# Windowed rotary attention, top-k compressed attention and expert feed-forward over batched sequences

A Trainium2 kernel in raw Bass, and a series of changes to it. Each change is traced through the code, then its result is given.

The kernel takes the batch two sequences at a time, and `pipeline` interleaves `first` for pair i + 1 with the steps of `second` for pair i through the calls `side(k)`. Each engine runs its own instruction stream, and named semaphores, waited for at `count(i, per_pair, k)`, order one engine against another. The `link` chains do the same inside one engine: an instruction raises the link semaphore and the engine waits for it before going on. In each of two layers of `first`, VectorE writes the cosine term of the rotary product into `bufC`, GpSimd writes the sine term into `bufA`, and one of the two engines adds `bufA` into `bufC`. TensorE then transposes `bufC` in `turn_qk`, and the scores, the softmax and the product with the values follow.

## The inputs

The reference program's inputs, by name, type and shape:

~~~text
L0_attn_hidden_states: float32 [16, 256, 128]
L0_attn_qkv_w: float32 [384, 128]
L0_attn_q_norm_w: float32 [128]
L0_attn_k_norm_w: float32 [128]
L0_attn_lr_proj_w: float32 [12, 128]
L0_attn_lr_proj_b: float32 [12]
L0_attn_w0: float32 [4, 64, 32]
L0_attn_w1: float32 [4, 32, 64]
L0_attn_w2: float32 [4, 64, 32]
L0_ffn_wqkv: float32 [2, 128, 1536]
L0_ffn_q_scale: float32 [2, 64]
L0_ffn_k_scale: float32 [2, 64]
L0_ffn_wo: float32 [2, 512, 128]
L0_ffn_ln_g: float32 [2, 128]
L0_ffn_ln_b: float32 [2, 128]
L0_ffn_w1: float32 [2, 128, 682]
L0_ffn_b1: float32 [2, 682]
L0_ffn_w2: float32 [2, 341, 128]
L0_ffn_b2: float32 [2, 128]
L1_attn_Wq: float32 [128, 128]
L1_attn_bq: float32 [128]
L1_attn_Wk: float32 [128, 128]
L1_attn_bk: float32 [128]
L1_attn_Wv: float32 [128, 128]
L1_attn_bv: float32 [128]
L1_attn_Wo: float32 [128, 128]
L1_attn_bo: float32 [128]
L1_ffn_gate_w: float32 [8, 128]
L1_ffn_w1: float32 [8, 512, 128]
L1_ffn_b1: float32 [8, 512]
L1_ffn_w2: float32 [8, 128, 512]
L1_ffn_b2: float32 [8, 128]
~~~

## The kernel

This version passes the check below. Parts that the changes do not touch are left out, as marked.

~~~python
import math
from contextlib import ExitStack
import concourse.bass as bass
from concourse import mybir
F32 = mybir.dt.float32
BF16 = mybir.dt.bfloat16
U32 = mybir.dt.uint32
ALU = mybir.AluOpType
ACT = mybir.ActivationFunctionType
AX_X = mybir.AxisListType.X
P = 128
B, S, D = 16, 256, 128
TILES = S // P
SLOTS = 2
PAIRS = B // SLOTS
NT = SLOTS * TILES
NH, DH, DHID = 4, 32, 64
DEPTH, HEADS, DIM_HEAD, WINDOW = 2, 8, 64, 64
INNER = HEADS * DIM_HEAD
HID = int(D * 4 * 2 / 3)
CH = [(c * P, min(P, HID - c * P)) for c in range((HID + P - 1) // P)]
EXPERTS, HIDDEN = 8, 512
EC = HIDDEN // P
COMP, TOP_K = 4, 64
SC = S // COMP
BIG = 3.0e38
DVE_LINKS = (94, 96)
POOL_LINKS = (4, 8)
ACT_LINKS = (16, 2)
HEAD_STEPS, LAYER_STEPS = 7, 14
BLOCK = [HEAD_STEPS + LAYER_STEPS * l for l in range(DEPTH)]
STEPS = HEAD_STEPS + LAYER_STEPS * DEPTH + 1
L, M = BLOCK
ENTER, TURN_Y, PROJECT, SCORES, TURN_COMB, EXPERT_BIAS = 0, 1, 2, 3, 5, 6
UP = [4, L, L + 4, L + 7, L + 11, M, M + 4, M + 7]
DOWN = [6, L + 2, L + 5, L + 10, L + 13, M + 2, M + 5, M + 10]
ADD = [L, L + 3, L + 6, L + 11, M, M + 3, M + 6, M + 11]
TOP = [4, 5, L + 3, L + 4, L + 6, L + 7, L + 8, L + 9, L + 12, L + 13, M + 3, M + 4, M + 6, M + 7, M + 8, M + 9]
TOP_DONE = TOP[3::4]
SOFTMAX = [k + 1 for k in TOP_DONE]
COMBINE = [k + 2 for k in TOP_DONE]
P_TURN = [k + 3 for k in TOP_DONE]
ATTEND = [P_TURN[1] + 1, P_TURN[3] + 1]
ADD_ATTENTION = [k + 1 for k in ATTEND]
LN_EXP = "natural_log_exp_and_others"
LN_SCALE = 2.0 ** 16
def count(i, per_pair, k):
    return (i - 1) * per_pair + k + 1
def build(nc, x_d, out_d, w):
    ctx = ExitStack()
    with ctx:
        def sb(name, shape, dt=F32):
            return ctx.enter_context(nc.sbuf_tensor(name, shape, dt))
        def sem(name):
            return ctx.enter_context(nc.semaphore(name))
        ident = sb("ident", [P, P])
        identb = sb("identb", [P, P], BF16)
        bandb = sb("bandb", [P, TILES, P], BF16)
# ... lines 59 to 125 left out
        oT = bufA[:].rearrange("p (s t) a b -> p s (t a b)", s=SLOTS)[:, :, 0:4 * S].rearrange("p s (k n) -> p s k n", k=4)
        vmix = ge[:].rearrange("p s c n -> p s (c n)")[:, :, 0:INNER]
        x1 = sb("x1", [P, NT, P])
        yn = sb("yn", [P, NT, P])
# ... lines 130 to 146 left out
        a_qT = sb("a_qT", [P, SLOTS, S])
        a_kT = sb("a_kT", [P, SLOTS, S + SC])
        a_v = sb("a_v", [P, SLOTS, TILES, P])
        a_pT = sb("a_pT", [P, SLOTS, TILES, S])
        a_oT = sb("a_oT", [P, SLOTS, S])
        hbuf = sb("hbuf", [P, EC, NT * P])
        ps0 = ctx.enter_context(nc.psum_tensor("ps0", [P, 4, 512], F32))
        ps1 = ctx.enter_context(nc.psum_tensor("ps1", [P, 4, 512], F32))
        MOE_OUT, MISC = 2, 3
        loaded = [sem("tables_loaded"), sem("first_loaded"), sem("second_loaded")]
        x_loaded = sem("x_loaded")
        x_used = sem("x_used")
        stored = sem("stored")
        consts = sem("consts_ready")
        prep_a = sem("dve_prep")
        dlink = [sem("dve_link_first"), sem("dve_link_second")]
        plink = [sem("pool_link_first"), sem("pool_link_second")]
        alink = [sem("act_link_first"), sem("act_link_second")]
        start_link = sem("dve_link_start")
        act_start_link = sem("act_link_start")
        names = """xn_ready xnT_done h0_ready q0_done q0_sq qn0_ready qT0_done qT0_ready gu_done th_ready hid_ready o0_done
        qk_done qk_sq qn_ready u_ready r_ready s_ready s1_ready vmix_ready qkT_done qkT_ready v_done v_ready sim_done max_ready p_ready rl_ready pn_ready pn1_ready x1b_ready
        pT_done pT_ready oT_done oT_ready x1T_done h2_ready h2tok_done hn_ready hnT_done hnT_ready gate_done w1_done gelu_ready
        u2_ready x2T_done h1_ready x2T_ready x2_done x1_ready y_ready yTp_done yT_ready proj_done qk1_ready kc_ready logit_ready
        e_ready comb_ready combT_done combT_ready b2_done acc0_ready sc_done raw_ready top_ready cm_ready cmax_ready
        sp_ready ex_ready pw_ready pwT_done pwT_ready at_done at_ready wo_done out_ready h_done relu_done eo_done
        acc_done half_ready var_ready rstd_ready fwn_ready fwr_ready qkn_ready qkr_ready""".split()
        g = {n: sem(n) for n in names}
        block = ctx.enter_context(nc.Block())
        n_load = [0, 0, 0]
        @block.sync
        def _(sp):
            def load(dst, src, part=0):
                n_load[part] += 1
                sp.dma_start(dst, src).then_inc(loaded[part], 16)
            xv = x_d.rearrange("b (t p) d -> p (b t) d", p=P)
            ov = out_d.rearrange("b (t p) d -> p (b t) d", p=P)
            sp.dma_start(x0[:], xv[:, 0:NT, :]).then_inc(x_loaded, 16)
            sp.wait_ge(consts, 1)
            load(ident[:], w["ident"])
            load(band, w["band"].rearrange("t p n -> p t n"))
            load(causal[:], w["causal"])
            load(rot_cos, w["rot_cos"].rearrange("(t p) a n -> p t a n", p=P))
# ... lines 190 to 204 left out
            load(w1[:], w["w1"].rearrange("l p n -> p l n"), 1)
            for c, (o, n) in enumerate(CH):
                load(w2[0:n, :, c, :], w["w2"][:, o:o + n, :].rearrange("l p n -> p l n"), 1)
            for t, n in ((a_wq, "a_wq"), (a_wk, "a_wk"), (a_wv, "a_wv"), (a_wo, "a_wo"), (m_gate, "m_gate"),
# ... lines 209 to 231 left out
        def tok(t):
            return slice(t * P, (t + 1) * P)
        weight_readers = (nc.tensor, nc.vector)
        def pipeline(eng, first, second):
            first(1, lambda k: None, None)
            if eng in weight_readers:
                eng.wait_ge(loaded[2], 16 * n_load[2])
            with eng.Fori(1, PAIRS) as i:
                first(i + 1, lambda k: second(i, k, i + 1), i)
            for k in range(STEPS):
                second(PAIRS, k, None)
        @block.gpsimd
        def _(pool):
            def chain(part, per_pair):
                n = 0
                def link(i, ins):
                    nonlocal n
                    ins.then_inc(plink[part], 1)
                    pool.wait_ge(plink[part], count(i, per_pair, n % per_pair))
                    n += 1
                return link
            link0, link1 = chain(0, POOL_LINKS[0]), chain(1, POOL_LINKS[1])
            def first(i, side, before):
                for k in range(HEAD_STEPS):
                    side(k)
                for l in range(DEPTH):
                    step = BLOCK[l]
                    for j, (s, t) in enumerate(units):
                        pool.wait_ge(g["qn_ready"], count(i, 8, 4 * l + j))
                        for h in range(2):
                            src = bufB[:, j].rearrange("p (a h) n -> p a h n", a=2)[:, :, :, 32 * (1 - h):32 * (2 - h)]
                            dst = bufA[:, j].rearrange("p (a h) n -> p a h n", a=2)[:, :, :, 32 * h:32 * h + 32]
                            tab = tab_sin[:, l, t, :, 32 * h:32 * h + 32].unsqueeze(2).to_broadcast([P, 2, HEADS, 32])
                            last = nc.gpsimd.tensor_tensor(dst, src, tab, ALU.mult)
                        last.then_inc(g["r_ready"], 1)
                        if t == 0:
                            pool.wait_ge(g["r_ready"], count(i, 8, 4 * l + j))
                            pool.wait_ge(g["u_ready"], count(i, 8, 4 * l + j))
                            nc.gpsimd.tensor_tensor(bufC[:, j], bufC[:, j], bufA[:, j], ALU.add).then_inc(g["s_ready"], 1)
                    pool.wait_ge(g["r_ready"], count(i, 8, 4 * l + 3))
                    for s in slots:
                        pool.wait_ge(g["v_ready"], count(i, 8, 4 * l + 2 * s + 1))
                        pool.nop(nofuse=True)
                        link0(i, nc.gpsimd.tensor_copy(vmix[0:64, s, :], v[0:64, s, 1, :]))
                        pool.nop(nofuse=True)
                        nc.gpsimd.tensor_copy(vmix[64:128, s, :], v[64:128, s, 0, :]).then_inc(g["vmix_ready"], 1)
                        pool.wait_ge(g["vmix_ready"], count(i, 4, 2 * l + s))
                    for k in range(5):
                        side(step + k)
                    for j in (0, 2):
                        pool.wait_ge(g["rl_ready"], count(i, 8, 4 * l + j))
                        pv = bufB[:, j].rearrange("p a b -> p (a b)").rearrange("p (h n) -> p h n", h=HEADS)
                        nc.gpsimd.tensor_tensor(pv, pv, ssq[:, j, 0:8].unsqueeze(2).to_broadcast([P, HEADS, P]),
                                                ALU.mult).then_inc(g["pn_ready"], 1)
                    for k in range(5, LAYER_STEPS):
                        side(step + k)
                side(STEPS - 1)
            def second(i, k, after):
                if k == SCORES:
                    for j, (s, t) in enumerate(units):
                        pool.wait_ge(g["raw_ready"], count(i, NT, j))
                        pool.nop(nofuse=True)
                        if t == 1:
                            nc.gpsimd.tensor_copy(csc[:, j, 0:P], raw[:, j, 0:P])
                        nc.gpsimd.tensor_tensor(csc[:, j, tok(t)], raw[:, j, tok(t)], causal[:], ALU.add).then_inc(g["cm_ready"], 1)
                if k in TOP_DONE:
                    j = TOP_DONE.index(k)
                    pool.wait_ge(g["top_ready"], count(i, NT, j))
                    link1(i, nc.gpsimd.tensor_tensor(wrk[:, j], wrk[:, j], raw[:, j, 0:S], ALU.subtract))
                    pool.nop(nofuse=True)
                    link1(i, nc.gpsimd.tensor_scalar(wrk[:, j], wrk[:, j], 0.0, None, ALU.is_lt))
                    nc.gpsimd.tensor_tensor(wrk[:, j], wrk[:, j], raw[:, j, 0:S], ALU.mult).then_inc(g["sp_ready"], 1)
            pipeline(pool, first, second)
        @block.scalar
        def _(act):
            nc.scalar.preload_act_table_set(LN_EXP)
            n_link = [0, 0]
            def rsqrt(i, part, out, x, scale, bias, ready):
                n, per_pair = n_link[part], ACT_LINKS[part]
                nc.scalar.activation(out, x, ACT.Ln, scale=scale).then_inc(alink[part], 1)
                act.wait_ge(alink[part], count(i, per_pair, n % per_pair))
                n_link[part] += 1
                nc.scalar.activation(out, out, ACT.Exp, scale=-0.5, bias=bias).then_inc(ready, 1)
            def ln_root_of(i, part, k):
                s = k % 2
                act.wait_ge(g["var_ready"], count(i, 8, k))
                rsqrt(i, part, rstd[:, 2 * s:2 * s + 2], vareps[:, 2 * s:2 * s + 2], 1.0, 0.0, g["rstd_ready"])
            for s in slots:
                act.wait_ge(g["var_ready"], s + 1)
# ... lines 321 to 325 left out
            def first(i, side, before):
# ... lines 327 to 354 left out
                for l in range(DEPTH):
                    step = BLOCK[l]
                    def square(j):
                        t = j % 2
                        act.wait_ge(g["qk_done"], count(i, 8, 4 * l + j))
                        nc.scalar.activation(bufA[:, j].rearrange("p (a h) n -> p a (h n)", a=2),
                                             ps0[:, 2 * t:2 * t + 2, :], ACT.Square).then_inc(g["qk_sq"], 1)
                    def root(j):
                        act.wait_ge(g["qkn_ready"], count(i, 8, 4 * l + j))
                        rsqrt(i, 0, ssq[:, j], qk_n[:, j], LN_SCALE, ln_root[:], g["qkr_ready"])
                    def values(s):
                        for t in tiles:
                            act.wait_ge(g["v_done"], count(i, 8, 4 * l + 2 * s + t))
                            nc.scalar.copy(v[:, s, t, :], ps1[:, t, :]).then_inc(g["v_ready"], 1)
                    def turned(j):
                        s, t = units[j]
                        act.wait_ge(g["qkT_done"], count(i, 8, 4 * l + j))
                        nc.scalar.copy(qkT[:, s, :, tok(t)], ps0[:, 2 * t:2 * t + 2, :].rearrange("p a (b n) -> p (a b) n", n=P)
                                       ).then_inc(g["qkT_ready"], 1)
                    def turned_p(j):
                        t = j % 2
                        act.wait_ge(g["pT_done"], count(i, 8, 4 * l + j))
                        nc.scalar.copy(bufC[:, j].rearrange("p (a h) n -> p a (h n)", a=2), ps0[:, 2 * t:2 * t + 2, :]
                                       ).then_inc(g["pT_ready"], 1)
# ... lines 379 to 397 left out
                    for j, (s, t) in enumerate(units):
                        act.wait_ge(g["max_ready"], count(i, 8, 4 * l + j))
                        for h in range(HEADS):
                            last = nc.scalar.activation(
                                bufB[:, j].rearrange("p a b -> p (a b)")[:, h * P:(h + 1) * P],
                                ps0[:, 2 * t + h // 4, P * (h % 4):P * (h % 4) + P], ACT.Exp, scale=8.0,
                                bias=ssq[:, j, 8 + h:9 + h], accum_out=ssq[:, j, h:h + 1])
                        last.then_inc(g["p_ready"], 1)
                    side(step + 5)
                    turned_p(0)
# ... lines 408 to 492 left out
        def _(dve):
            def vt(out, a, b, op):
                return nc.vector.tensor_tensor(out, a, b, op)
            nc.vector.memset(fw_gate[:], 0.0)
# ... lines 497 to 502 left out
            def newton(link, y, x, t):
                link(nc.vector.scalar_tensor_tensor(t, y, -0.5, y, ALU.mult, ALU.mult))
                link(vt(t, t, x, ALU.mult))
                return nc.vector.scalar_tensor_tensor(y, t, 1.5, y, ALU.add, ALU.mult)
            def after_wait(op, *args, **kw):
                dve.nop(nofuse=True)
                return op(*args, **kw)
            def moments(link, s, src):
                for t in tiles:
                    last = nc.vector.bn_stats(stats[:, 2 * s + t, :], src(t))
                link(last)
                for t in tiles:
                    last = after_wait(nc.vector.bn_aggr, meanvar[:, 2 * s + t, :], stats[:, 2 * s + t, :])
                link(last)
                nc.vector.tensor_scalar(vareps[:, 2 * s:2 * s + 2], meanvar[:, 2 * s:2 * s + 2, 1], 1e-5, None, ALU.add
                                        ).then_inc(g["var_ready"], 1)
            def normalise(link, s, src, dst, ready):
                js = slice(2 * s, 2 * s + 2)
                link(newton(link, rstd[:, js], vareps[:, js], newt[:, js, 0]))
                for t in tiles:
                    j = 2 * s + t
                    last = nc.vector.tensor_scalar(dst[:, j], src(t), meanvar[:, j, 0:1], rstd[:, j:j + 1],
                                                   ALU.subtract, ALU.mult)
                last.then_inc(ready, 1)
            def start_chain():
                n = 0
                def link(ins):
                    nonlocal n
                    n += 1
                    ins.then_inc(start_link, 1)
                    dve.wait_ge(start_link, n)
                return link
# ... lines 535 to 552 left out
            dve.wait_ge(prep_a, 3)
            def chain(part, per_pair):
                n = 0
                def link(i, ins):
                    nonlocal n
                    ins.then_inc(dlink[part], 1)
                    dve.wait_ge(dlink[part], count(i, per_pair, n % per_pair))
                    n += 1
                def links():
                    return n
                return link, links
            link0, links0 = chain(0, DVE_LINKS[0])
            link1, links1 = chain(1, DVE_LINKS[1])
            def first(i, side, before):
                def link(ins):
                    link0(i, ins)
# ... lines 569 to 581 left out
                for s in slots:
# ... lines 583 to 590 left out
                    link(after_wait(nc.vector.reciprocal, hr0[:, js], hs0[:, js]))
                    link(vt(hr0[:, js], hr0[:, js], rrb, ALU.mult))
                    vt(q0s[:, js].rearrange("p t (h n) -> p (t h) n", h=NH), q0[:, js].rearrange("p t (h n) -> p (t h) n", h=NH),
                       hr0[:, js].rearrange("p t h -> p (t h)").unsqueeze(2).to_broadcast([P, 2 * NH, DH]), ALU.mult
                       ).then_inc(g["qn0_ready"], 1)
                side(2)
                for s in slots:
                    dve.wait_ge(g["th_ready"], count(i, 2, s))
                    for p in range(2):
                        last = nc.vector.scalar_tensor_tensor(th[:, s, p], th[:, s, p], 1.0, ps0[:, 2 * s + p, 0:S], ALU.add, ALU.mult)
                    link(last)
                    for p in range(2):
# ... lines 603 to 605 left out
                for s in slots:
                    dve.wait_ge(g["o0_done"], count(i, 2, s))
                    vt(res[:, 2 * s:2 * s + 2], ps0[:, 2 * s + 1, 0:S].rearrange("p (t n) -> p t n", t=2), x0[:, 2 * s:2 * s + 2],
                       ALU.add).then_inc(x_used, 1)
                for k in range(4, HEAD_STEPS):
                    side(k)
                for l in range(DEPTH):
                    step = BLOCK[l]
                    def squared_norms(j):
                        dve.wait_ge(g["qk_sq"], count(i, 8, 4 * l + j))
                        link(nc.vector.tensor_reduce(qk_n[:, j], bufA[:, j], AX_X, ALU.add))
                        nc.vector.tensor_scalar(qk_n[:, j], qk_n[:, j], 1e-24, None, ALU.max).then_inc(g["qkn_ready"], 1)
                    def unit_norms(j):
                        t = j % 2
                        dve.wait_ge(g["qkr_ready"], count(i, 8, 4 * l + j))
                        dve.wait_ge(g["qkn_ready"], count(i, 8, 4 * l + j))
                        link(newton(link, ssq[:, j], qk_n[:, j], newt[:, j]))
                        vt(bufB[:, j], ps0[:, 2 * t:2 * t + 2, :].rearrange("p a (h n) -> p (a h) n", n=DIM_HEAD),
                           ssq[:, j].unsqueeze(2).to_broadcast([P, 16, DIM_HEAD]), ALU.mult).then_inc(g["qn_ready"], 1)
                    def cos_part(j):
                        t = j % 2
                        dve.wait_ge(g["qn_ready"], count(i, 8, 4 * l + j))
                        vt(bufC[:, j].rearrange("p (a h) n -> p a h n", a=2), bufB[:, j].rearrange("p (a h) n -> p a h n", a=2),
                           tab_cos[:, l, t].unsqueeze(2).to_broadcast([P, 2, HEADS, DIM_HEAD]), ALU.mult
                           ).then_inc(g["u_ready"], 1)
                    def rotated(j):
                        dve.wait_ge(g["r_ready"], count(i, 8, 4 * l + j))
                        dve.wait_ge(g["u_ready"], count(i, 8, 4 * l + j))
                        vt(bufC[:, j], bufC[:, j], bufA[:, j], ALU.add).then_inc(g["s1_ready"], 1)
                    squared_norms(0)
                    squared_norms(1)
                    unit_norms(0)
                    cos_part(0)
                    side(step)
                    unit_norms(1)
                    squared_norms(2)
                    cos_part(1)
                    side(step + 1)
                    unit_norms(2)
                    squared_norms(3)
                    cos_part(2)
                    unit_norms(3)
                    rotated(1)
                    cos_part(3)
                    side(step + 2)
                    side(step + 3)
                    rotated(3)
                    side(step + 4)
                    def row_maxima(j):
                        t = j % 2
                        dve.wait_ge(g["sim_done"], count(i, 8, 4 * l + j))
                        sim = ps0[:, 2 * t:2 * t + 2, :].rearrange("p a (h n) -> p (a h) n", n=P)
                        link(nc.vector.tensor_reduce(ssq[:, j, 8:16], sim, AX_X, ALU.max))
                        nc.vector.tensor_scalar_mul(ssq[:, j, 8:16], ssq[:, j, 8:16], -8.0).then_inc(g["max_ready"], 1)
                    def over_sums(j):
                        dve.wait_ge(g["p_ready"], count(i, 8, 4 * l + j))
                        after_wait(nc.vector.reciprocal, ssq[:, j, 0:8], ssq[:, j, 0:8]).then_inc(g["rl_ready"], 1)
                        if j % 2 == 1:
                            dve.wait_ge(g["rl_ready"], count(i, 8, 4 * l + j))
                            pv = bufB[:, j].rearrange("p a b -> p (a b)").rearrange("p (h n) -> p h n", h=HEADS)
                            vt(pv, pv, ssq[:, j, 0:8].unsqueeze(2).to_broadcast([P, HEADS, P]), ALU.mult
                               ).then_inc(g["pn1_ready"], 1)
                    row_maxima(0)
                    row_maxima(1)
                    over_sums(0)
                    row_maxima(2)
                    over_sums(1)
                    row_maxima(3)
# ... lines 674 to 677 left out
                    for s in slots:
                        dve.wait_ge(g["x1T_done"], count(i, 4, 2 * l + s))
                        pr = ps0[:, s, 0:S]
                        vt(hT[0:64, s, 0:S], pr[0:64], xT[0:64, s], ALU.add)
                        vt(hT[64:128, s, 1:S + 1], pr[64:128], xT[64:128, s], ALU.add).then_inc(g["h2_ready"], 1)
                        vt(x1T[:, s], pr, xT[:, s], ALU.add)
                    side(step + 9)
                    for s in slots:
# ... lines 686 to 711 left out
                    for s in slots:
# ... lines 713 to 719 left out
                        nc.vector.scalar_tensor_tensor(xT[:, s], pr, b2[:, l:l + 1], x1T[:, s], ALU.add, ALU.add
                                                       ).then_inc(g["x2T_ready" if l else "h1_ready"], 1)
                    side(step + 13)
                side(STEPS - 1)
                assert links0() % DVE_LINKS[0] == 0, links0()
            def second(i, k, after):
                def link(ins):
                    link1(i, ins)
                if k == ENTER:
                    dve.wait_ge(g["x2_done"], count(i, 1, 0))
                    dve.wait_ge(g["xn_ready"], count(i + 1, 2, 1))
                    vt(x1[:], ps0[:, 1, :].rearrange("p (j n) -> p j n", n=P), res[:], ALU.add).then_inc(g["x1_ready"], 1)
                    dve.wait_ge(g["x1_ready"], count(i, 1, 0))
                    for s in slots:
# ... lines 734 to 738 left out
                if k == PROJECT:
                    dve.wait_ge(g["y_ready"], count(i, 2, 1))
                    vt(x1[:], x1[:], a_bo[:].unsqueeze(1).to_broadcast([P, NT, P]), ALU.add).then_inc(g["x1b_ready"], 1)
                    dve.wait_ge(g["proj_done"], count(i, 1, 0))
                    for s in slots:
# ... lines 744 to 752 left out
                    nc.vector.tensor_copy(g_f[:], g_i[:])
                    vt(g_l[:], g_l[:], g_m[:, :, 0:1].to_broadcast([P, NT, EXPERTS]), ALU.subtract).then_inc(g["logit_ready"], 1)
                    for s in slots:
                        dve.wait_ge(g["qk1_ready"], count(i, 2, s))
                        link(nc.vector.tensor_reduce(kcs[:, s], a_kT[:, s, 0:S].rearrange("p (c n) -> p c n", n=COMP), AX_X, ALU.add))
                        nc.vector.tensor_scalar_mul(a_kT[:, s, S:S + SC], kcs[:, s], 1.0 / COMP).then_inc(g["kc_ready"], 1)
                if k == SCORES:
# ... lines 760 to 766 left out
                    link(after_wait(nc.vector.reciprocal, g_s[:], g_s[:]))
                    vt(comb[:], comb[:], g_s[:].unsqueeze(2).to_broadcast([P, NT, EXPERTS]), ALU.mult).then_inc(g["comb_ready"], 1)
                if k == HEAD_STEPS:
                    dve.wait_ge(g["b2_done"], count(i, 1, 0))
                    dve.wait_ge(g["x1b_ready"], count(i, 1, 0))
                    dve.wait_ge(stored, 16 * i)
                    vt(y_out[:], ps1[:, MISC, :].rearrange("p (j n) -> p j n", n=P), x1[:], ALU.add).then_inc(g["acc0_ready"], 1)
                if k in ADD:
                    e = ADD.index(k)
# ... lines 776 to 802 left out
                if k in COMBINE:
# ... lines 804 to 812 left out
                    nc.vector.scalar_tensor_tensor(w4, raw[:, j, S:].unsqueeze(2).to_broadcast([P, SC, COMP]),
                                                   lsum[:, j, 2:3], w4, ALU.mult, ALU.add).then_inc(g["pw_ready"], 1)
                if k in ADD_ATTENTION:
                    s = ADD_ATTENTION.index(k)
# ... lines 817 to 827 left out
        def _(pe):
            def mm(out, a, b, start=True, stop=True):
                return nc.tensor.matmul(out, a, b, start=start, stop=stop)
            pe.wait_ge(prep_a, 3)
            def first(i, side, before):
# ... lines 833 to 852 left out
                for s in slots:
                    pe.wait_ge(g["qT0_ready"], count(i, 2, s))
                    for p in range(2):
                        r = slice(64 * p, 64 * p + 64)
                        mm(ps0[:, 2 * s + p, 0:S], fw_gate[r, :], q0T[r, s, :])
                        last = mm(ps0[:, 2 * s + p, S:2 * S], fw_up[r, :], q0T[r, s, :])
                    last.then_inc(g["gu_done"], 1)
                side(3)
                side(4)
                for s in slots:
                    pe.wait_ge(g["hid_ready"], count(i, 2, s))
                    for t in tiles:
                        for p in range(2):
                            last = mm(ps0[:, 2 * s + 1, P * t + 64 * p:P * t + 64 * p + 64], th[:, s, p, tok(t)], fw_down[:, p, :])
                    last.then_inc(g["o0_done"], 1)
                side(5)
# ... lines 869 to 871 left out
                for l in range(DEPTH):
                    step = BLOCK[l]
                    def q_and_k(j):
                        s, t = units[j]
                        if j < 2 and l == 0:
                            pe.wait_ge(x_used, count(i, 2, j))
                        if j < 2 and l == 1:
                            pe.wait_ge(g["h1_ready"], count(i, 2, j))
                        if j >= 2:
                            pe.wait_ge(g["qn_ready"], count(i, 8, 4 * l + j - 2))
                        mm(ps0[:, 2 * t, :], hT[:, s, tok(t)], wqkv[:, l, 0:INNER])
                        mm(ps0[:, 2 * t + 1, :], hT[:, s, tok(t)], wqkv[:, l, INNER:2 * INNER]).then_inc(g["qk_done"], 1)
                    def values(s):
                        for t in tiles:
                            if s == 1:
                                pe.wait_ge(g["v_ready"], count(i, 8, 4 * l + t))
                            elif before is not None:
                                e = max(e for e in range(EXPERTS) if UP[e] <= step)
                                pe.wait_ge(g["relu_done"], count(before, EXPERTS * EC, EC * e + EC - 2 + t))
                            mm(ps1[:, t, :], hT[:, s, tok(t)], wqkv[:, l, 2 * INNER:3 * INNER]).then_inc(g["v_done"], 1)
                    def turn_qk(j):
                        s, t = units[j]
                        pe.wait_ge(g["s1_ready" if t else "s_ready"], count(i, 4, 2 * l + s))
                        if j < 2:
                            pe.wait_ge(g["qn_ready"], count(i, 8, 4 * l + j + 2))
                        else:
                            pe.wait_ge(g["qkT_ready"], count(i, 8, 4 * l + j - 2))
                        for a in range(8):
                            last = nc.tensor.transpose(ps0[:, 2 * t + a // 4, P * (a % 4):P * (a % 4) + P],
                                                       bufC[:, j].rearrange("p a b -> p (a b)")[:, a * P:(a + 1) * P], ident[:])
                        last.then_inc(g["qkT_done"], 1)
                    q_and_k(0)
                    q_and_k(1)
                    side(step)
                    q_and_k(2)
                    values(0)
                    side(step + 1)
                    q_and_k(3)
                    values(1)
                    side(step + 2)
                    turn_qk(0)
                    turn_qk(1)
                    side(step + 3)
                    turn_qk(2)
                    turn_qk(3)
                    side(step + 4)
                    for j, (s, t) in enumerate(units):
                        if j < 2:
                            pe.wait_ge(g["qkT_ready"], count(i, 8, 4 * l + j + 2))
                        else:
                            pe.wait_ge(g["p_ready"], count(i, 8, 4 * l + j - 2))
                        for h in range(2):
                            o = ps0[:, 2 * t + h, :]
                            mm(o, identb[:], bandb[:, t, :].unsqueeze(1).to_broadcast([P, 4, P]), stop=False)
                            r = slice(64 * h, 64 * h + 64)
                            for a in range(4):
                                c = a * P
                                q, kk = qkT[r, s, a], qkT[r, s, 4 + a]
                                if t == 0:
                                    last = mm(o[:, c:c + P], q[:, 0:P], kk[:, 0:P], start=False, stop=(a == 3))
                                else:
                                    mm(o[:, c:c + 64], q[:, P:2 * P], kk[:, P:P + 64], start=False, stop=False)
                                    mm(o[0:64, c + 64:c + P], q[:, P:P + 64], kk[:, 64:P], start=False, stop=(a == 3))
                                    last = mm(o[64:128, c + 64:c + P], q[:, P + 64:2 * P], kk[:, P + 64:2 * P],
                                              start=False, stop=(a == 3))
                        last.then_inc(g["sim_done"], 1)
                    side(step + 5)
                    for j, (s, t) in enumerate(units):
                        pe.wait_ge(g["pn1_ready" if t else "pn_ready"], count(i, 4, 2 * l + s))
                        if j < 2:
                            pe.wait_ge(g["p_ready"], count(i, 8, 4 * l + j + 2))
                        else:
                            pe.wait_ge(g["pT_ready"], count(i, 8, 4 * l + j - 2))
# ... lines 945 to 951 left out
                    for j, (s, t) in enumerate(units):
                        pe.wait_ge(g["pT_ready"], count(i, 8, 4 * l + max(j, 2 + t)))
                        if t == 1:
                            pe.wait_ge(g["vmix_ready"], count(i, 4, 2 * l + s))
                        pT = bufC[:, j].rearrange("p a b -> p (a b)").rearrange("p (h n) -> p h n", n=P)
                        for a in range(4):
# ... lines 958 to 967 left out
                    for s in slots:
                        pe.wait_ge(g["oT_ready"], count(i, 8, 4 * l + (3 if s else 2)))
                        for a in range(4):
                            last = mm(ps0[:, s, 0:S], wo[:, l, a, :], oT[:, s, a, :], start=(a == 0), stop=(a == 3))
# ... lines 972 to 984 left out
                    def hidden(s, half, c):
                        o, n = CH[c]
                        bank = 2 if c == 2 else (s if half else 3)
                        at = c * S if c < 2 else (1 - half) * S
                        return mm(ps0[0:n, bank, at:at + S], w1[:, l, half * HID + o:half * HID + o + n], hnT[:, s, :])
# ... lines 990 to 1013 left out
            def second(i, k, after):
# ... lines 1015 to 1030 left out
                if k == SCORES:
                    for j, (s, t) in enumerate(units):
                        pe.wait_ge(g["kc_ready"], count(i, 2, s if j != 1 else 1))
                        if j >= 2:
                            pe.wait_ge(g["raw_ready"], count(i, NT, j - 2))
                        mm(ps1[:, j % 2, 0:S + SC], a_qT[:, s, tok(t)], a_kT[:, s, 0:S + SC]).then_inc(g["sc_done"], 1)
                if k == TURN_COMB:
                    pe.wait_ge(g["comb_ready"], count(i, 1, 0))
# ... lines 1039 to 1041 left out
                if k in UP:
                    e = UP.index(k)
                    for c in range(EC):
# ... lines 1045 to 1049 left out
                        for l in range(DEPTH):
                            if after is not None and c < 2 and UP[e] > BLOCK[l] + 1 and (e == 0 or UP[e - 1] <= BLOCK[l] + 1):
                                pe.wait_ge(g["v_ready"], count(after, 8, 4 * l + 2 + c))
                        mm(ps1[:, c % 2, :], m_w1[:, e, c * P:(c + 1) * P], yT[:].rearrange("p s n -> p (s n)")
                           ).then_inc(g["h_done"], 1)
# ... lines 1055 to 1114 left out
def kernel(**inputs):
# ... lines 1116 to 1146 left out
    for name, value in w.items():
        arrays["in_" + name] = np.ascontiguousarray(value)
        aps[name] = nc.dram_tensor("in_" + name, value.shape, mybir.dt.from_np(value.dtype), kind="ExternalInput").ap()
    x_d = nc.dram_tensor("x", x.shape, mybir.dt.float32, kind="ExternalInput").ap()
    out_d = nc.dram_tensor("out", x.shape, mybir.dt.float32, kind="ExternalOutput").ap()
# ... lines 1152 to 1155 left out
~~~

## The check

Each version is built for the chip and then run in the instruction-level simulator with its race detector on. The run must end, and the outputs must be finite and agree with the reference within bounds. A version can fail by a data race (a PSUM bank conflict among them), a semaphore race, a deadlock, NaN or inf, wrong values, a read of memory that it has not written, or a refusal by the build. The simulator fills memory that was never written with NaN and refuses most reads of bytes that still belong to an earlier tile.

## Change 1, to the kernel above

~~~diff
--- before.py
+++ after.py
@@ -25,7 +25,7 @@
 SC = S // COMP
 BIG = 3.0e38
 DVE_LINKS = (94, 96)
-POOL_LINKS = (4, 8)
+POOL_LINKS = (2, 8)
 ACT_LINKS = (16, 2)
 HEAD_STEPS, LAYER_STEPS = 7, 14
 BLOCK = [HEAD_STEPS + LAYER_STEPS * l for l in range(DEPTH)]
@@ -165,7 +165,7 @@
         start_link = sem("dve_link_start")
         act_start_link = sem("act_link_start")
         names = """xn_ready xnT_done h0_ready q0_done q0_sq qn0_ready qT0_done qT0_ready gu_done th_ready hid_ready o0_done
-        qk_done qk_sq qn_ready u_ready r_ready s_ready s1_ready vmix_ready qkT_done qkT_ready v_done v_ready sim_done max_ready p_ready rl_ready pn_ready pn1_ready x1b_ready
+        qk_done qk_sq qn_ready u_ready r_ready vmix_ready qkT_done qkT_ready v_done v_ready sim_done max_ready p_ready rl_ready pn_ready pn1_ready x1b_ready
         pT_done pT_ready oT_done oT_ready x1T_done h2_ready h2tok_done hn_ready hnT_done hnT_ready gate_done w1_done gelu_ready
         u2_ready x2T_done h1_ready x2T_ready x2_done x1_ready y_ready yTp_done yT_ready proj_done qk1_ready kc_ready logit_ready
         e_ready comb_ready combT_done combT_ready b2_done acc0_ready sc_done raw_ready top_ready cm_ready cmax_ready
@@ -264,10 +264,6 @@
                             tab = tab_sin[:, l, t, :, 32 * h:32 * h + 32].unsqueeze(2).to_broadcast([P, 2, HEADS, 32])
                             last = nc.gpsimd.tensor_tensor(dst, src, tab, ALU.mult)
                         last.then_inc(g["r_ready"], 1)
-                        if t == 0:
-                            pool.wait_ge(g["r_ready"], count(i, 8, 4 * l + j))
-                            pool.wait_ge(g["u_ready"], count(i, 8, 4 * l + j))
-                            nc.gpsimd.tensor_tensor(bufC[:, j], bufC[:, j], bufA[:, j], ALU.add).then_inc(g["s_ready"], 1)
                     pool.wait_ge(g["r_ready"], count(i, 8, 4 * l + 3))
                     for s in slots:
                         pool.wait_ge(g["v_ready"], count(i, 8, 4 * l + 2 * s + 1))
@@ -628,10 +624,6 @@
                         vt(bufC[:, j].rearrange("p (a h) n -> p a h n", a=2), bufB[:, j].rearrange("p (a h) n -> p a h n", a=2),
                            tab_cos[:, l, t].unsqueeze(2).to_broadcast([P, 2, HEADS, DIM_HEAD]), ALU.mult
                            ).then_inc(g["u_ready"], 1)
-                    def rotated(j):
-                        dve.wait_ge(g["r_ready"], count(i, 8, 4 * l + j))
-                        dve.wait_ge(g["u_ready"], count(i, 8, 4 * l + j))
-                        vt(bufC[:, j], bufC[:, j], bufA[:, j], ALU.add).then_inc(g["s1_ready"], 1)
                     squared_norms(0)
                     squared_norms(1)
                     unit_norms(0)
@@ -644,12 +636,10 @@
                     unit_norms(2)
                     squared_norms(3)
                     cos_part(2)
+                    side(step + 2)
                     unit_norms(3)
-                    rotated(1)
                     cos_part(3)
-                    side(step + 2)
                     side(step + 3)
-                    rotated(3)
                     side(step + 4)
                     def row_maxima(j):
                         t = j % 2
@@ -891,14 +881,17 @@
                             mm(ps1[:, t, :], hT[:, s, tok(t)], wqkv[:, l, 2 * INNER:3 * INNER]).then_inc(g["v_done"], 1)
                     def turn_qk(j):
                         s, t = units[j]
-                        pe.wait_ge(g["s1_ready" if t else "s_ready"], count(i, 4, 2 * l + s))
+                        pe.wait_ge(g["r_ready"], count(i, 8, 4 * l + j))
+                        pe.wait_ge(g["u_ready"], count(i, 8, 4 * l + j))
                         if j < 2:
                             pe.wait_ge(g["qn_ready"], count(i, 8, 4 * l + j + 2))
                         else:
                             pe.wait_ge(g["qkT_ready"], count(i, 8, 4 * l + j - 2))
                         for a in range(8):
-                            last = nc.tensor.transpose(ps0[:, 2 * t + a // 4, P * (a % 4):P * (a % 4) + P],
-                                                       bufC[:, j].rearrange("p a b -> p (a b)")[:, a * P:(a + 1) * P], ident[:])
+                            o = ps0[:, 2 * t + a // 4, P * (a % 4):P * (a % 4) + P]
+                            for part, buf in enumerate((bufC, bufA)):
+                                last = mm(o, buf[:, j].rearrange("p a b -> p (a b)")[:, a * P:(a + 1) * P], ident[:],
+                                          start=(part == 0), stop=(part == 1))
                         last.then_inc(g["qkT_done"], 1)
                     q_and_k(0)
                     q_and_k(1)
~~~

The add of the two rotary terms moves from GpSimd and VectorE to TensorE, where turn_qk accumulates bufC and bufA against ident, s_ready and s1_ready go, and POOL_LINKS[0] becomes 2. Two things are to be checked: whether each link0 wait, counted with POOL_LINKS[0], covers the vmix copy before it, and whether turn_qk reads bufC and bufA only after both are complete.

`first` calls `link0` once in `for s in slots:`, which makes 2 per layer and 4 per pair. With `POOL_LINKS[0]` at 2 the waits are for 1, 2, 1, 2 in pair 1 and 3, 4, 3, 4 in pair 2, where `plink[0]` already stands at 4. Most pass early, and none can block. The two copies write partitions 0:64 and 64:128, so neither needs the other. The second raises `vmix_ready`. The Trainium skill, "GPSIMD Engine Reference", has an instruction complete when all eight cores are done, each core taking its shares in order. `vmix_ready`, which GpSimd and TensorE both wait for, therefore covers both copies.

`cos_part(j)` raises `u_ready` on writing `bufC[:, j]`; the second product into `bufA[:, j]` raises `r_ready`. Each posts 4 per layer in order of j, and `turn_qk` waits for both at `count(i, 8, 4 * l + j)`. Per block, `start=(part == 0)` opens a group that `bufA` closes before the next start. By "PSUM — Partial Sum Buffer" that start clears bits, not data, so finished blocks keep their sums. `square` of the next layer overwrites `bufA` after a later `qk_done`, which TensorE posts behind these matmuls. The moved `side(step + 2)` passes k = 9 or 23, which of the printed step lists are only in `DOWN`, and the printed VectorE lines do not use `DOWN`.

Verdict: it passes the check.

Result: the version passed the check.

## Change 2, on top of change 1

~~~diff
--- before.py
+++ after.py
@@ -25,7 +25,7 @@
 SC = S // COMP
 BIG = 3.0e38
 DVE_LINKS = (94, 96)
-POOL_LINKS = (2, 8)
+POOL_LINKS = (4, 8)
 ACT_LINKS = (16, 2)
 HEAD_STEPS, LAYER_STEPS = 7, 14
 BLOCK = [HEAD_STEPS + LAYER_STEPS * l for l in range(DEPTH)]
@@ -888,10 +888,8 @@
                         else:
                             pe.wait_ge(g["qkT_ready"], count(i, 8, 4 * l + j - 2))
                         for a in range(8):
-                            o = ps0[:, 2 * t + a // 4, P * (a % 4):P * (a % 4) + P]
-                            for part, buf in enumerate((bufC, bufA)):
-                                last = mm(o, buf[:, j].rearrange("p a b -> p (a b)")[:, a * P:(a + 1) * P], ident[:],
-                                          start=(part == 0), stop=(part == 1))
+                            last = nc.tensor.transpose(ps0[:, 2 * t + a // 4, P * (a % 4):P * (a % 4) + P],
+                                                       bufC[:, j].rearrange("p a b -> p (a b)")[:, a * P:(a + 1) * P], ident[:])
                         last.then_inc(g["qkT_done"], 1)
                     q_and_k(0)
                     q_and_k(1)
~~~

In turn_qk the pair of accumulating matmuls over bufC and bufA becomes one transpose of bufC, and POOL_LINKS[0] goes from 2 to 4. Two things are to be checked: whether POOL_LINKS[0] equals the number of link0 calls per pair, and whether bufC[:, j] holds the sum of both rotary terms when turn_qk transposes it.

`link0` is called once per slot, with 2 slots and `DEPTH` = 2, so a pair makes 4 calls. With `POOL_LINKS[0]` at 4, `n % per_pair` runs 0, 1, 2, 3, and pair i waits for 4(i - 1) + 1 up to 4i. Each wait equals the increment of its own copy, so this place is right.

In the version it starts from, `cos_part(j)` writes `bufB` times `tab_cos` into `bufC[:, j]` and raises `u_ready`. GpSimd writes `bufB`, with its 32-wide halves exchanged, times `tab_sin` into `bufA[:, j]` and raises `r_ready`. The sum existed only in PSUM, where `turn_qk` started a group with `bufC` and accumulated `bufA`.

The new line transposes `bufC` alone. Both waits still hold, so no order is broken, but what `u_ready` announces is the cosine product and not a sum. `turned` copies these blocks into `qkT`, and every score is formed from queries and keys without their sine term. The softmax with `scale=8.0` then weights the values wrongly in both layers, so the output departs from the reference.

Verdict: it gives wrong values.

Result: the version gave wrong values.

~~~text
output 0 (16, 256, 128): relative error 3.702e-02 (under 2e-2 is asked for); farthest at (4, 1, 66): -1.9374351501464844 for 0.088359534740448
~~~

## Change 3, on top of change 1

~~~diff
--- before.py
+++ after.py
@@ -25,7 +25,7 @@
 SC = S // COMP
 BIG = 3.0e38
 DVE_LINKS = (94, 96)
-POOL_LINKS = (2, 8)
+POOL_LINKS = (4, 8)
 ACT_LINKS = (16, 2)
 HEAD_STEPS, LAYER_STEPS = 7, 14
 BLOCK = [HEAD_STEPS + LAYER_STEPS * l for l in range(DEPTH)]
@@ -264,7 +264,6 @@
                             tab = tab_sin[:, l, t, :, 32 * h:32 * h + 32].unsqueeze(2).to_broadcast([P, 2, HEADS, 32])
                             last = nc.gpsimd.tensor_tensor(dst, src, tab, ALU.mult)
                         last.then_inc(g["r_ready"], 1)
-                    pool.wait_ge(g["r_ready"], count(i, 8, 4 * l + 3))
                     for s in slots:
                         pool.wait_ge(g["v_ready"], count(i, 8, 4 * l + 2 * s + 1))
                         pool.nop(nofuse=True)
~~~

POOL_LINKS[0] goes from 2 to 4, and GpSimd no longer waits for its own fourth r_ready of the layer before the vmix copies. Two things are to be checked: whether GpSimd's products in bufA and reads of bufB stay ordered against later accesses by the remaining waits, and whether POOL_LINKS[0] equals the number of link0 calls per pair.

The products for j read `bufB[:, j]` and write `bufA[:, j]`, and the second raises `r_ready`. `turn_qk(j)` waits for `count(i, 8, 4 * l + j)`, so TensorE has passed all four counts of the layer before its score matmuls. ScalarE's `ACT.Exp` into `bufB[:, j]` waits for `max_ready`, `row_maxima` waits for `sim_done`, and those matmuls post `sim_done`; the overwrite therefore follows GpSimd's reads. `square` of the next layer writes `bufA` after a later `qk_done`, and TensorE completes matmuls in program order, so `turn_qk` has read `bufA` by then. The vmix copies read `v` and write `vmix`, which lies over `ge`. They name neither `bufA` nor `bufB`, and their own wait on `v_ready` stays. The removed wait ordered no data that they need.

`link0` is called once per slot in 2 slots and 2 layers, which is 4 per pair. With `POOL_LINKS[0]` at 4 the waits are 1, 2, 3, 4 in pair 1 and 5 to 8 in pair 2, each the count that the copy just issued will post.

Verdict: it passes the check.

Result: the version passed the check.

## Change 4, to the kernel above

~~~diff
--- before.py
+++ after.py
@@ -644,12 +644,10 @@
                     unit_norms(2)
                     squared_norms(3)
                     cos_part(2)
+                    side(step + 2)
                     unit_norms(3)
-                    rotated(1)
                     cos_part(3)
-                    side(step + 2)
                     side(step + 3)
-                    rotated(3)
                     side(step + 4)
                     def row_maxima(j):
                         t = j % 2
~~~

In VectorE's order for a layer the calls rotated(1) and rotated(3) are taken out, and side(step + 2) moves ahead of unit_norms(3). Two things are to be checked: whether side(step + 2) can finish before unit_norms(3) without a circular wait among the engines, and whether s1_ready reaches the counts that turn_qk waits for at odd j.

Pair 1 is traced as `first(1, lambda k: None, None)`, so `side(step + 2)` holds no instruction there and `unit_norms(3)` follows `cos_part(2)`. Its input comes from `q_and_k(3)`, whose one wait is for `qn_ready` at 2. In layer 0 `qn_ready` reaches 4, and the moved line holds nothing up.

`s1_ready` is raised in `rotated`, once per call. The calls for 1 and 3 in two layers made up the 4 per pair of `count(i, 4, 2 * l + s)`. With both gone the semaphore stays at 0. TensorE passes `turn_qk(0)` on `s_ready` and posts `qkT_done` = 1, and then `turn_qk(1)` waits for `s1_ready` >= 1.

ScalarE's `turned(1)` needs `qkT_done` >= 2. VectorE stands in `row_maxima(0)`, which needs `sim_done` >= 1, and TensorE posts that only after `turn_qk(3)`. GpSimd waits for `rl_ready` >= 1, which VectorE raises in `over_sums(0)`, behind `row_maxima(0)`. All three wait on TensorE, GpSimd through VectorE, and TensorE waits for an increment that left with the calls. The missing sine term in odd `bufC[:, j]` is a second fault, but that transpose never starts.

Verdict: it deadlocks.

Result: the version deadlocked.

~~~text
DeadlockException: Deadlock detected!
simulate(): machine quiescent with 25 timeline(s) still parked — deadlock:
  core 0 I-1627: parked on SemWait { wait: SyncWait { sync_type: semaphore, id: 140, ant_name: Some("sim_done"), wait_mode: sem_ge_imm, wait_value: Some(1), wait_reg: None }, receive_overhead_ns: 7 }
  core 0 I-1629: parked on DeviceAcquire { device: Engine { engine: DVE, component: WAIT_STAGE }, role: OTHER, parts: DeviceParts { mask: 65535, mode: 0 } }
  core 0 I-1631: parked on DeviceAcquire { device: Engine { engine: DVE, component: WAIT_STAGE }, role: OTHER, parts: DeviceParts { mask: 65535, mode: 0 } }
  core 0 I-1633: parked on DeviceAcquire { device: Engine { engine: DVE, component: WAIT_STAGE }, role: OTHER, parts: DeviceParts { mask: 65535, mode: 0 } }
[cut]
~~~
